# A change to a kernel

A Trainium2 kernel in Tile for eight cores. Each change is traced through the code before it is run; then its result is given, and at the end why.

## The inputs

From the reference program:

~~~python
kernel_name = 'mk_adj_ffn_d1_adj_r2_e5c3f9'
~~~

The reference program's inputs, by name, type and shape, before any split over the cores:

~~~text
x: bfloat16 [2048, 512]
adj: bfloat16 [2048, 2048]
L0_gnn_W_seq: bfloat16 [512, 512]
L0_gnn_a1: bfloat16 [32]
L0_gnn_a2: bfloat16 [32]
L0_gnn_W_out: bfloat16 [512, 512]
L0_gnn_b_out: bfloat16 [512]
L0_ffn_router_w: bfloat16 [512, 8]
L0_ffn_w1: bfloat16 [8, 512, 2048]
L0_ffn_w2: bfloat16 [8, 2048, 512]
~~~

## The kernel

This version passes the check below.

~~~python
import numpy as np
import ml_dtypes
import concourse.bass as bass
from concourse import mybir
A = mybir.AluOpType
AF = mybir.ActivationFunctionType
AX = mybir.AxisListType
BF = mybir.dt.bfloat16
F32 = mybir.dt.float32
F16 = mybir.dt.float16
I32 = mybir.dt.int32
G8 = [list(range(8))]
R8 = ("core_a", "core_b", "hbm")
SAFE = 40.0
H, DH, D, N, F, E, C = 16, 32, 512, 2048, 2048, 8, 256
NA = 6
ND = 6
NP = 4
NB = ND + NP
PW = 33
VO, WO, NO, DO = 0, H * PW, H * PW + 2 * NB, H * PW + 2 * NB + 2 * NA
MW = DO + NA * PW
def input_shard_spec():
    return {
        "x": (R8, None),
        "adj": (R8, None),
        "L0_ffn_w1": (R8, None, None),
        "L0_ffn_w2": (R8, None, None),
    }
def _consts():
    p = np.arange(128)
    ident = np.eye(128)
    bmask = np.zeros((128, 4, 2, H))
    for c in range(4):
        for q in range(4):
            bmask[32 * q : 32 * q + 32, c, :, 4 * c + q] = 1.0
    tri_incl = (p[:, None] <= p[None, :]).astype(np.float64)
    tri_str = (p[:, None] < p[None, :]).astype(np.float64)
    ones = np.ones((128, 128))
    iota = np.tile(np.arange(128)[None, :], (128, 1))
    tok = np.zeros((128, 16, 2))
    for k in range(16):
        r, t = divmod(k, 2)
        tok[:, k, 0] = r * 256 - 4096
        tok[:, k, 1] = 2 * p + t
    t1 = np.concatenate([ident, bmask.reshape(128, 128), np.tile(np.eye(32), (4, 1))], axis=1)
    t2 = np.concatenate([tri_incl, tri_str, ones, iota, iota + 1, tok.reshape(128, 32)], axis=1)
    esel = np.zeros((16, 16, 128))
    for h in range(16):
        esel[h, h, :] = 1.0
    bf = ml_dtypes.bfloat16
    return t1.astype(bf), t2.astype(bf), esel.reshape(16, 2048).astype(bf)
def kernel(tc, ins, outs):
    nc = tc.nc
    V, S, P, T = nc.vector, nc.scalar, nc.gpsimd, nc.tensor
    x, adj, out = ins["x"], ins["adj"], outs[0]
    t1_np, t2_np, esel_np = _consts()
    t1_d = nc.inline_tensor(t1_np, name="ctable1")
    t2_d = nc.inline_tensor(t2_np, name="ctable2")
    esel_d = nc.inline_tensor(esel_np, name="cesel")
    RW = D + 4
    x1n_all_d = nc.dram_tensor("x1n_all", [N, RW // 2], F32)
    with (
        tc.sbuf_pool(name="main", bufs=1) as sb,
        tc.sbuf_pool(name="work", bufs=2) as wk,
        tc.psum_pool(name="psJ", bufs=1) as pj,
    ):
        at_cm = tc.sbuf_pool(name="att", bufs=1)
        at = at_cm.__enter__()
        xs = sb.tile([128, 2, D], BF, name="xs")
        nc.sync.dma_start(out=xs[:], in_=x[:, :].rearrange("(p t) f -> p t f", t=2))
        ct1 = sb.tile([128, 288], BF, name="ct1")
        nc.sync.dma_start(out=ct1[:], in_=t1_d[:, :])
        ident = ct1[:, 0:128]
        bmask = ct1[:, 128:256].rearrange("p (c w h) -> p c w h", c=4, w=2)
        mod32 = ct1[:, 256:288]
        wseq = [at.tile([128, D], BF, name=f"wseq{k}") for k in range(4)]
        for k in range(4):
            nc.sync.dma_start(out=wseq[k][:], in_=ins["L0_gnn_W_seq"][k * 128 : (k + 1) * 128, :])
        avec = at.tile([128, 2, DH], BF, name="avec")
        for w, nm in enumerate(("L0_gnn_a1", "L0_gnn_a2")):
            nc.sync.dma_start(out=avec[:, w], in_=ins[nm][:].partition_broadcast(128))
        adjn = [at.tile([128, N], BF, name=f"adjn{t}") for t in range(2)]
        for t in range(2):
            nc.sync.dma_start(out=adjn[t][:], in_=adj[:, :].rearrange("(p t) j -> p t j", t=2)[:, t])
        esel = at.tile([16, 16, 128], BF, name="esel")
        nc.sync.dma_start(out=esel[:], in_=esel_d[:, :].rearrange("k (h p) -> k h p", h=16))
        ct2 = sb.tile([128, 672], BF, name="ct2")
        nc.sync.dma_start(out=ct2[:], in_=t2_d[:, :])
        tri_i, tri_s, ones = ct2[:, 0:128], ct2[:, 128:256], ct2[:, 256:384]
        iota, iota1, tokc = ct2[:, 384:512], ct2[:, 512:640], ct2[:, 640:672]
        rw = sb.tile([128, 4, E + 1], BF, name="rw")
        nc.sync.dma_start(out=rw[:, :, 0:E], in_=ins["L0_ffn_router_w"][:, :].rearrange("(k p) e -> p k e", p=128))
        bout = sb.tile([1, D], BF, name="bout")
        nc.sync.dma_start(out=bout[:], in_=ins["L0_gnn_b_out"][:].unsqueeze(0))
        mine = [at.tile([128, MW // 2], F32, name=f"mine{t}") for t in range(2)]
        every = [at.tile([128, 8, MW // 2], F32, name=f"every{t}") for t in range(2)]
        def send(cc, sem, out_ap, in_ap, repeat=None, rearrange=None):
            inc = cc.remote_dma_broadcast_einops(out_ap, in_ap, remote_sem=sem, repeat=repeat, rearrange=rearrange)
            trigger = cc.last_trigger
            cc.wait_inc(sem, inc, acquire=[out_ap])
            return trigger
        def group(outs_, stream):
            return tc.collective(replica_groups=G8, shared_outs=outs_, sems=len(outs_), stream=stream)
        def after(later, earlier):
            tc.add_manual_dep(later.ins, earlier.ins.name, mybir.DependencyInfo(
                mybir.DependencyClass.NoSync, mybir.DependencyReason.SCHED_ONLY), reason="issue order on one engine")
        def order(*ops):
            for later, earlier in zip(ops[1:], ops):
                after(later, earlier)
        P.memset(rw[:, :, E : E + 1], 1.0)
        wz = sb.tile([128, 256], BF, name="wz")
        P.memset(wz[:], 0.0)
        spare = pj.tile([128, 512], F32, name="spare")
        def warm(n, rhs, behind=None):
            for _ in range(n):
                op = T.matmul(spare[:, 256:512], wz[:, 0:128], rhs, start=True, stop=True)
                if behind is not None:
                    after(op, behind)
            return op
        warm(16, wz[:])
        dummy = sb.tile([128, 1], F32, name="dummy")
        V.memset(dummy[:], 0.0)
        S.activation(dummy[:], dummy[:], AF.Exp)
        mhalf = sb.tile([128, 1], F32, name="mhalf")
        V.memset(mhalf[:], -0.5)
        def row_stats(src, mv, rs, t, marks=None):
            st = wk.tile([128, 6], F32, name="bnst")
            V.bn_stats(st[:], src)
            V.bn_aggr(mv[:, t], st[:])
            op = V.tensor_scalar(mv[:, t, 1:2], mv[:, t, 1:2], 1e-5, None, A.add)
            if marks is not None:
                marks.append(op)
            P.tensor_tensor(rs[:, t : t + 1], mv[:, t, 1:2], mhalf[:], A.pow)
        mv1 = sb.tile([128, 2, 2], F32, name="mv1")
        rs1 = sb.tile([128, 2], F32, name="rs1")
        score = at.tile([128, 2, 2 * H], F32, name="score")
        sclip = at.tile([128, 2, 2 * H], F32, name="sclip")
        s2m = at.tile([128, 2, H + 1], F32, name="s2m")
        s2all = at.tile([128, 8, 2, H + 1], F32, name="s2all")
        xc = at.tile([128, 2, D], BF, name="xc")
        for t in range(2):
            row_stats(xs[:, t], mv1, rs1, t)
            V.tensor_scalar(xc[:, t], xs[:, t], mv1[:, t, 0:1], None, A.subtract)
        acf = at.tile([128, 2], F32, name="acf")
        bd = at.tile([128, 4, 2, H], BF, name="bd")
        asel = at.tile([128, 2, DH], F32, name="asel")
        V.tensor_tensor(asel[:], avec[:], mod32.unsqueeze(1).broadcast_to([128, 2, DH]), A.mult)
        V.tensor_reduce(acf[:], asel[:], AX.X, A.add)
        for w in range(2):
            V.tensor_scalar(bd[:, :, w], bmask[:, :, w], acf[:, w : w + 1], None, A.mult)
        wT = at.tile([128, 4, 4, 128], BF, name="wT")
        wa = at.tile([128, 4, 2 * H], BF, name="wa")
        u = at.tile([128, 2, H], BF, name="u")
        brs = at.tile([128, 2, H], F32, name="brs")
        winv = at.tile([128, 2, NA], F32, name="winv")
        xcT = at.tile([128, 4, 256], BF, name="xcT")
        uT = at.tile([16, 256], BF, name="uT")
        diag = at.tile([128, 2, NA, 128], BF, name="diag")
        U = at.tile([128, NB, 256], BF, name="U")
        adjT = at.tile([128, 16, 256], BF, name="adjT")
        ident16 = sb.tile([128, 128], F16, name="ident16")
        P.tensor_copy(ident16[:], ident)
        ncr = sb.tile([128, E], F32, name="ncr")
        with tc.psum_pool(name="psA", bufs=3) as pa:
            for t in range(2):
                pt = pa.tile([128, 4, 128], BF, name="ptA")
                for k in range(4):
                    T.transpose(pt[:, k], xc[:, t, k * 128 : (k + 1) * 128], ident)
                V.tensor_copy(xcT[:, :, t * 128 : (t + 1) * 128], pt[:])
            pwa = pa.tile([128, 4, 2 * H], F32, name="psm", bufs=2)
            for k in range(4):
                pt = pa.tile([128, 4, 128], BF, name="ptA")
                for c in range(4):
                    T.transpose(pt[:, c], wseq[k][:, c * 128 : (c + 1) * 128], ident)
                S.copy(wT[:, k], pt[:])
                for c in range(4):
                    T.matmul(pwa[:, k], wT[:, k, c], bd[:, c].rearrange("p w h -> p (w h)"), start=(c == 0), stop=(c == 3))
            deg = sb.tile([128, 2], F32, name="deg")
            iso = sb.tile([128, 2], F32, name="iso")
            junk2 = at.tile([128, N], BF, name="junk2", bufs=1)
            junk = at.tile([128, N], BF, name="junk", bufs=1)
            V.tensor_scalar(junk[:], adjn[0][:], 1.0, 0.0, A.mult, A.add, accum_out=deg[:, 0:1])
            S.activation(junk2[:], adjn[1][:], AF.Copy, accum_out=deg[:, 1:2])
            fixes = []
            for t in range(2):
                V.tensor_scalar(iso[:, t : t + 1], deg[:, t : t + 1], 0.0, None, A.is_equal)
                fixes.append(V.tensor_scalar(adjn[t][:], adjn[t][:], iso[:, t : t + 1], None, A.max))
            wa_copy = V.tensor_copy(wa[:], pwa[:])
            after(wa_copy, fixes[0])
            ag_cm = group([e[:] for e in every], "values")
            ag = ag_cm.__enter__()
            for t in range(2):
                psc = pa.tile([128, 2 * H], F32, name="psm", bufs=2)
                pseq = pa.tile([128, D], F32, name="pseq", bufs=2)
                for k in range(4):
                    T.matmul(psc[:], xcT[:, k, t * 128 : (t + 1) * 128], wa[:, k], start=(k == 0), stop=(k == 3))
                for k in range(4):
                    T.matmul(pseq[:], xcT[:, k, t * 128 : (t + 1) * 128], wseq[k][:], start=(k == 0), stop=(k == 3))
                m = mine[t][:].bitcast(BF)
                vv = m[:, VO : VO + H * PW].rearrange("p (h c) -> p h c", c=PW)
                V.tensor_scalar(score[:, t], psc[:], rs1[:, t : t + 1], None, A.mult)
                V.tensor_scalar(sclip[:, t], score[:, t], SAFE, -SAFE, A.min, A.max)
                S.activation(vv[:, :, DH], sclip[:, t, H : 2 * H], AF.Exp)
                S.activation(winv[:, t], sclip[:, t, H : H + NA], AF.Exp, scale=-0.8)
                S.activation(m[:, WO:NO].rearrange("p (h two) -> p h two", two=2),
                             sclip[:, t, H + NA :].unsqueeze(2).broadcast_to([128, NB, 2]), AF.Exp, scale=-0.8)
                S.activation(u[:, t], sclip[:, t, 0:H], AF.Exp, scale=0.8)
                V.tensor_scalar(brs[:, t], vv[:, :, DH], rs1[:, t : t + 1], None, A.mult)
                V.tensor_scalar(m[:, NO:DO].bitcast(F32), winv[:, t], -1.0, None, A.mult)
                V.tensor_tensor(vv[:, :, 0:DH], pseq[:].rearrange("p (h d) -> p h d", d=DH),
                                brs[:, t].unsqueeze(2).broadcast_to([128, H, DH]), A.mult)
                last_v = V.tensor_tensor(
                    m[:, DO:].rearrange("p (h c) -> p h c", c=PW), vv[:, 0:NA, :],
                    winv[:, t].unsqueeze(2).broadcast_to([128, NA, PW]), A.mult)
                send(ag, ag.sems[t], every[t][:], mine[t][:], repeat="R p f -> S p R f")
            ag_cm.__exit__(None, None, None)
            after(fixes[1], last_v)
            P.tensor_copy(s2m[:, :, 0:H], score[:, :, H:])
            sabs = at.tile([128, 2, 2 * H], F32, name="sabs")
            P.tensor_scalar(sabs[:], score[:], -1.0, None, A.mult)
            after(V.tensor_tensor(sabs[:], sabs[:], score[:], A.max), last_v)
            V.tensor_reduce(s2m[:, :, H], sabs[:], AX.X, A.max)
            with group([s2all[:].rearrange("p r t c -> p r (t c)")], "scores") as cc:
                send(cc, cc.sems[0], s2all[:].rearrange("p r t c -> p r (t c)"), s2m[:].rearrange("p t c -> p (t c)"),
                     repeat="R p f -> S p R f")
            put = pa.tile([16, 256], BF, name="psm", bufs=2)
            for t in range(2):
                T.transpose(put[:, t * 128 : (t + 1) * 128], u[:, t], ident)
            V.tensor_copy(uT[:], put[:])
            P.tensor_tensor(diag[:], ident.unsqueeze(1).unsqueeze(1).broadcast_to([128, 2, NA, 128]),
                            u[:, :, 0:NA].unsqueeze(3).broadcast_to([128, 2, NA, 128]), A.mult)
            adjn_j = [a[:].rearrange("p (r q s) -> p r s q", r=8, s=2) for a in adjn]
            for kk in range(NB // 2):
                pu = pa.tile([128, 2, 256], F32, name="pseq", bufs=2)
                for q in range(2):
                    T.matmul(pu[:, q], esel[:, NA + 2 * kk + q, :], uT[:], start=True, stop=True)
                S.copy(U[:, 2 * kk : 2 * kk + 2], pu[:])
            def transpose_adj(s, pool):
                for t in range(2):
                    for r0 in (0, 4):
                        if pool is None:
                            pt = spare[:, 0:256].bitcast(BF).rearrange("p (q f) -> p q f", q=4)
                        else:
                            pt = pool.tile([128, 4, 128], BF, name="ptA")[:]
                        for q in range(4):
                            T.transpose(pt[:, q], adjn_j[t][:, r0 + q, s], ident)
                        k0 = 8 * s + r0
                        (S.copy if t == 0 else V.tensor_copy)(adjT[:, k0 : k0 + 4, t * 128 : (t + 1) * 128], pt)
            transpose_adj(0, pa)
        smax = at.tile([128, 1], F32, name="smax")
        sflag = at.tile([128, 1], BF, name="sflag")
        flag = at.tile([1, 1], I32, name="flag")
        wout = sb.tile([128, 4, D], BF, name="wout")
        w1s = sb.tile([128, 4, F], BF, name="w1s")
        w2s = sb.tile([128, 16, D], BF, name="w2s")
        for w in (wout, w1s, w2s):
            P.tensor_copy(w[:, 0, 0:1], every[1][:, 7, 0:1].bitcast(BF)[:, 0:1])
        nc.sync.dma_start(out=wout[:], in_=ins["L0_gnn_W_out"][:, :].rearrange("(k p) f -> p k f", p=128))
        w1d = ins["L0_ffn_w1"][0].rearrange("(k p) f -> p k f", p=128)
        nc.sync.dma_start(out=w1s[:], in_=w1d)
        nc.sync.dma_start(out=w2s[:], in_=ins["L0_ffn_w2"][0].rearrange("(k p) f -> p k f", p=128))
        xsT = [sb.tile([128, 4, 128], BF, name=f"xsT{t}") for t in range(2)]
        hid = [sb.tile([128, D], F16, name=f"hid{t}") for t in range(2)]
        with tc.psum_pool(name="psX", bufs=3) as px, tc.psum_pool(name="psB", bufs=1) as pb:
            transpose_adj(1, None)
            acc = [[pb.tile([128, 8, PW], F32, name=f"acc{t}{g}") for g in range(2)] for t in range(2)]
            for kk in range(16):
                s, r = divmod(kk, 8)
                first, last = kk == 0, kk == 15
                ev = every[s][:, r].bitcast(BF)
                vk = ev[:, VO : VO + H * PW].rearrange("p (h c) -> p h c", c=PW)
                w2k = ev[:, WO:NO].rearrange("p (h two) -> p h two", two=2)
                nwk = ev[:, NO:DO].bitcast(F32)
                wA = at.tile([128, NA, 256], BF, name="wA", bufs=3)
                wD = at.tile([128, ND, 256], BF, name="wD", bufs=3)
                wP = at.tile([128, NP, 256], BF, name="wP", bufs=3)
                for g in range(NA // 2):
                    xp = px.tile([128, 2, 256], F32, name="xp")
                    for t in range(2):
                        T.matmul(xp[:, :, t * 128 : (t + 1) * 128], adjn_j[t][:, r, s], diag[:, t, 2 * g : 2 * g + 2],
                                 start=True, stop=True)
                    for q in range(2):
                        h = 2 * g + q
                        S.activation(wA[:, h], xp[:, q], AF.Relu, bias=nwk[:, h : h + 1])
                for eng, w, h0, n in ((P, wP, ND, NP), (V, wD, 0, ND)):
                    V.tensor_tensor(
                        w[:].rearrange("p h (i two) -> p h i two", two=2),
                        U[:, h0 : h0 + n].rearrange("p h (i two) -> p h i two", two=2),
                        w2k[:, h0 : h0 + n].unsqueeze(2).broadcast_to([128, n, 128, 2]), A.max)
                    mask_op = eng.tensor_tensor(w[:], w[:], adjT[:, kk].unsqueeze(1).broadcast_to([128, n, 256]), A.mult)
                for t in range(2):
                    sl = slice(t * 128, (t + 1) * 128)
                    T.matmul(acc[t][0][:, 0:NA], adjT[:, kk, sl], ev[:, DO:], start=first, stop=False)
                    for h in range(H):
                        w = wA[:, h] if h < NA else (wD[:, h - NA] if h < NA + ND else wP[:, h - NA - ND])
                        pv_op = T.matmul(acc[t][h // 8][:, h % 8], w[:, sl], vk[:, h],
                                 start=first and h == 8, stop=last and h % 8 == 7)
                if kk == 8:
                    flag_in = V.tensor_reduce(smax[:], s2all[:].rearrange("p r t c -> p (r t) c")[:, :, H], AX.X, A.max)
                    after(flag_in, mask_op)
                    V.tensor_scalar(sflag[:], smax[:], SAFE, None, A.is_gt)
                if kk == 10:
                    after(T.matmul(spare[0:1, 0:1], sflag[:], ones[:, 0:1], start=True, stop=True), pv_op)
                    V.tensor_copy(flag[:], spare[0:1, 0:1])
                if kk == 12:
                    unsafe = nc.values_load(flag[0:1, 0:1], min_val=0, max_val=128)
                if kk in (4, 6):
                    t = (kk - 4) // 2
                    pt = spare[:, 0:256].bitcast(BF).rearrange("p (q f) -> p q f", q=4)
                    for q in range(4):
                        tr = T.transpose(pt[:, q], xs[:, t, q * 128 : (q + 1) * 128], ident)
                        if q == 0:
                            after(tr, pv_op)
                    S.copy(xsT[t][:], pt)
                if kk == 7:
                    for q in range(4):
                        tr = T.matmul(spare[:, 256 : 256 + E], ones, rw[:, q, 0:E], start=(q == 0), stop=(q == 3))
                        if q == 0:
                            after(tr, pv_op)
                    after(V.tensor_scalar(ncr[:], spare[:, 256 : 256 + E], -1.0 / D, None, A.mult), mask_op)
                if kk == 14:
                    warm(8, wA[:, NA - 1], pv_op)
            with tc.If(unsafe > 0, preferred_fallthrough_block=False):
                s2_d = nc.dram_tensor("s2_row", [8, 128, 2], F32)
                with tc.sbuf_pool(name="fb", bufs=1) as fb:
                    for t in range(2):
                        for g in range(2):
                            V.memset(acc[t][g][:, :, DH], 1.0)
                    for g in range(2):
                        with tc.For_i(0, 8) as hh:
                            h = hh + 8 * g
                            s2h = fb.tile([128, 8, 2], F32, name="s2h")
                            V.tensor_copy(s2h[:].unsqueeze(3), s2all[:, :, :, bass.ds(h, 1)])
                            nc.sync.dma_start(out=s2_d[:, :, :].rearrange("r p s -> p r s"), in_=s2h[:])
                            s2b = fb.tile([128, N], F32, name="s2b")
                            nc.sync.dma_start(out=s2b[:], in_=s2_d[:, :, :].rearrange("r p s -> (r p s)").partition_broadcast(128))
                            vh = fb.tile([128, 2, 8, DH], BF, name="vh")
                            rb = fb.tile([128, 8], F32, name="rb")
                            for s in range(2):
                                ev = every[s][:].bitcast(BF)[:, :, bass.ds(h * PW, PW)]
                                V.reciprocal(rb[:], ev[:, :, DH])
                                V.tensor_tensor(vh[:, s], ev[:, :, 0:DH], rb[:].unsqueeze(2).broadcast_to([128, 8, DH]), A.mult)
                            for t in range(2):
                                sc = fb.tile([128, N], F32, name="sc")
                                lk = fb.tile([128, N], F32, name="lk")
                                pr = fb.tile([128, N], BF, name="pr")
                                prT = fb.tile([128, 16, 128], BF, name="prT")
                                mxr = fb.tile([128, 1], F32, name="mxr")
                                den = fb.tile([128, 1], F32, name="den")
                                V.tensor_scalar(sc[:], s2b[:], score[:, t, bass.ds(h, 1)], None, A.add)
                                V.scalar_tensor_tensor(lk[:], sc[:], 0.2, sc[:], A.mult, A.max)
                                V.tensor_scalar(sc[:], adjn[t][:], -1.0, 65500.0, A.add, A.mult)
                                V.tensor_tensor(lk[:], lk[:], sc[:], A.add)
                                V.tensor_reduce(mxr[:], lk[:], AX.X, A.max)
                                V.tensor_scalar(mxr[:], mxr[:], -1.0, None, A.mult)
                                S.activation(pr[:], lk[:], AF.Exp, bias=mxr[:], accum_out=den[:])
                                prj = pr[:].rearrange("p (r q s) -> p s r q", r=8, s=2)
                                for gg in range(4):
                                    ptp = px.tile([128, 2, 256], F32, name="xp")[:, 0].bitcast(BF).rearrange("p (q f) -> p q f", q=4)
                                    for q in range(4):
                                        T.transpose(ptp[:, q], prj[:, gg // 2, 4 * (gg % 2) + q], ident)
                                    V.tensor_copy(prT[:, 4 * gg : 4 * gg + 4], ptp)
                                pv = px.tile([128, 2, 256], F32, name="xp")[:, 0, 0:DH]
                                for k in range(16):
                                    T.matmul(pv, prT[:, k], vh[:, k // 8, k % 8], start=(k == 0), stop=(k == 15))
                                V.reciprocal(den[:], den[:])
                                V.tensor_scalar(acc[t][g][:, bass.ds(hh, 1), 0:DH], pv.unsqueeze(1), den[:], None, A.mult)
            for t in range(2):
                for g in range(2):
                    rec = wk.tile([128, 8], F32, name="rec")
                    V.reciprocal(rec[:], acc[t][g][:, :, DH])
                    V.tensor_tensor(hid[t][:, g * 256 : (g + 1) * 256].rearrange("p (h d) -> p h d", d=DH),
                                    acc[t][g][:, :, 0:DH], rec[:].unsqueeze(2).broadcast_to([128, 8, DH]), A.mult)
        at_cm.__exit__(None, None, None)
        po_cm = tc.sbuf_pool(name="post", bufs=1, reuse_waits="tile")
        po = po_cm.__enter__()
        mv2 = sb.tile([128, 2, 2], F32, name="mv2")
        rs2 = sb.tile([128, 2], F32, name="rs2")
        lg = sb.tile([128, 2, E], F32, name="lg")
        x1b = [sb.tile([128, D], BF, name=f"x1b{t}") for t in range(2)]
        x1n = [sb.tile([128, RW // 2], F32, name=f"x1n{t}") for t in range(2)]
        x1all = [po.tile([128, 8, D], BF, name=f"x1all{t}") for t in range(2)]
        oh = sb.tile([128, E, 2], BF, name="oh")
        gt = sb.tile([128, E, 2], BF, name="gt")
        rt = sb.tile([128, 8, 2], BF, name="rt")
        gr = sb.tile([128, 8, 2], BF, name="gr")
        x1n_rows = x1n_all_d[:, :].rearrange("(R p t) f -> t p R f", R=8, t=2)
        with tc.psum_pool(name="psC", bufs=2, reuse_waits="tile") as pc:
            ag_cm = group([x1n_rows[0], rt[:], x1n_rows[1], gr[:]], "rows")
            ag = ag_cm.__enter__()
            ebs, pzs, hidTs = [], [], []
            for t in range(2):
                pz = pc.tile([128, D], F32, name="pz")
                pzs.append(pz)
                hidTs.append(wk.tile([128, 4, 128], F16, name="hidT"))
            def turn(t, behind):
                for q in range(2):
                    pt = pc.tile([128, 2, 128], F16, name="ptH", bufs=3)
                    for k in (2 * q, 2 * q + 1):
                        tr = T.transpose(pt[:, k % 2], hid[t][:, k * 128 : (k + 1) * 128], ident16[:])
                        after(tr, behind)
                        behind = tr
                    if t == 0:
                        S.copy(hidTs[t][:, 2 * q : 2 * q + 2], pt[:])
                    else:
                        V.tensor_copy(hidTs[t][:, 2 * q : 2 * q + 2], pt[:])
                return tr
            def bias(t, behind):
                op = T.matmul(pzs[t][:], ones[0:1, :], bout[:], start=True, stop=False)
                after(op, behind)
                return op
            def proj(t, ks, behind):
                for k in ks:
                    op = T.matmul(pzs[t][:], hidTs[t][:, k], wout[:, k], start=False, stop=(k == 3))
                    after(op, behind)
                return op
            op = turn(0, pv_op)
            op = proj(0, (0, 1), bias(0, op))
            op = bias(1, proj(0, (2, 3), turn(1, op)))
            op = warm(5, wz[:], proj(1, range(4), op))
            pls = []
            for t in range(2):
                pl = pc.tile([128, E + 1], F32, name="pl")
                for k in range(4):
                    after(T.matmul(pl[:], xsT[t][:, k], rw[:, k], start=(k == 0), stop=False), op)
                pls.append(pl)
            elus = []
            for t in range(2):
                pz = pzs[t]
                ez = wk.tile([128, D], F32, name="ez")
                eb = wk.tile([128, D], F16, name="eb")
                S.activation(ez[:], pz[:], AF.Relu, scale=-1.0)
                S.activation(ez[:], ez[:], AF.Exp, scale=-1.0)
                elus.append(V.scalar_tensor_tensor(eb[:], ez[:], -1.0, pz[:], A.add, A.max))
                ebs.append(eb)
            def stats(t):
                st = wk.tile([128, 6], F32, name="bnst")
                ops = [
                    V.tensor_tensor(x1b[t][:], ebs[t][:], xs[:, t], A.add),
                    V.bn_stats(st[:], x1b[t][:]),
                    V.bn_aggr(mv2[:, t], st[:]),
                    V.tensor_scalar(mv2[:, t, 1:2], mv2[:, t, 1:2], 1e-5, None, A.add),
                ]
                P.tensor_tensor(rs2[:, t : t + 1], mv2[:, t, 1:2], mhalf[:], A.pow)
                return ops
            def normed(t):
                return [
                    V.tensor_copy(x1n[t][:, D // 2 : D // 2 + 1], mv2[:, t, 0:1]),
                    V.tensor_scalar(x1n[t][:, 0 : D // 2].bitcast(BF), x1b[t][:], mv2[:, t, 0:1], rs2[:, t : t + 1], A.subtract, A.mult),
                    V.reciprocal(x1n[t][:, D // 2 + 1 : D // 2 + 2], rs2[:, t : t + 1]),
                ]
            def logits(t):
                pt2 = pc.tile([128, 4, 128], F16, name="ptH", bufs=3)
                for k in range(4):
                    T.transpose(pt2[:, k], ebs[t][:, k * 128 : (k + 1) * 128], ident16[:])
                ebT = wk.tile([128, 4, 128], F16, name="ebT")
                S.copy(ebT[:], pt2[:])
                for k in range(4):
                    T.matmul(pls[t][:], ebT[:, k], rw[:, k], start=False, stop=(k == 3))
                sums = sb.tile([128, 1], F32, name=f"sums{t}")
                return [
                    V.tensor_copy(sums[:], pls[t][:, E : E + 1]),
                    V.scalar_tensor_tensor(lg[:, t], ncr[:], sums[:], pls[t][:, 0:E], A.mult, A.add),
                ]
            st0, lg0, no0 = stats(0), logits(0), normed(0)
            trig_t0 = send(ag, ag.sems[0], x1n_rows[0], x1n[0][:], repeat="R p f -> S p R f")
            lg1, st1 = logits(1), stats(1)
            order(*st0, elus[1], no0[0], no0[1], no0[2], st1[0], st1[1], *lg0, st1[2], *lg1, st1[3])
            mx = sb.tile([128, 2], F32, name="mx")
            cand = sb.tile([128, 2, E], F32, name="cand")
            first_i = sb.tile([128, 2], F32, name="first_i")
            iob = iota[:, 0:E].unsqueeze(1).broadcast_to([128, 2, E])
            mx_op = V.tensor_reduce(mx[:], lg[:], AX.X, A.max)
            after(mx_op, st1[3])
            V.tensor_tensor(cand[:], lg[:], mx[:].unsqueeze(2).broadcast_to([128, 2, E]), A.is_lt)
            V.scalar_tensor_tensor(cand[:], cand[:], 100.0, iob, A.mult, A.add)
            V.tensor_reduce(first_i[:], cand[:], AX.X, A.min)
            oh_op = V.tensor_tensor(oh[:].rearrange("p e t -> p t e"), iob,
                                    first_i[:].unsqueeze(2).broadcast_to([128, 2, E]), A.is_equal)
            trig_oh = send(ag, ag.sems[1], rt[:], oh[:], rearrange="R p S f -> S p R f")
            no1 = normed(1)
            order(oh_op, no1[1], no1[2], no1[0])
            trig_t1 = send(ag, ag.sems[2], x1n_rows[1], x1n[1][:], repeat="R p f -> S p R f")
            tc.declare_no_dep(trig_t1.ins, trig_t0.ins, reason="the two exchanges write different rows")
            nmx = sb.tile([128, 2], F32, name="nmx")
            es = sb.tile([128, 2], F32, name="es")
            ejunk = sb.tile([128, 2, E], F32, name="ejunk")
            nmx_op = V.scalar_tensor_tensor(nmx[:], mx[:], -1.0, rs2[:], A.mult, A.mult)
            after(nmx_op, no1[0])
            for t in range(2):
                S.activation(ejunk[:, t], lg[:, t], AF.Exp, bias=nmx[:, t : t + 1], scale=rs2[:, t : t + 1],
                             accum_out=es[:, t : t + 1])
            gate = sb.tile([128, 2], F32, name="gate")
            V.reciprocal(gate[:], es[:])
            V.tensor_copy(gt[:], gate[:].unsqueeze(1).broadcast_to([128, E, 2]))
            trig_gate = send(ag, ag.sems[3], gr[:], gt[:], rearrange="R p S f -> S p R f")
            ag_cm.__exit__(None, None, None)
            S.activation(dummy[:], es[:, 0:1], AF.Gelu_apprx_tanh)
            V.scalar_tensor_tensor(x1b[0][:, 0:1], rt[:, 0, 0:1], 0.0, x1b[0][:, 0:1], A.mult, A.add)
            with group([x1all[0][:]], "residual0") as cc:
                send(cc, cc.sems[0], x1all[0][:], x1b[0][:], repeat="R p f -> S p R f")
            pair = sb.tile([128, 8], BF, name="pair")
            V.tensor_tensor(pair[:], rt[:, :, 0], rt[:, :, 1], A.add)
            ppos = pc.tile([128, 8, 2], F32, name="pl")
            for t in range(2):
                T.matmul(ppos[:, :, t], tri_i, rt[:, :, 0], start=(t == 0), stop=False)
                T.matmul(ppos[:, :, t], tri_s if t == 0 else tri_i, rt[:, :, 1], start=False, stop=False)
            for d in range(1, 8):
                T.matmul(ppos[:, d:8, :], ones, pair[:, 0 : 8 - d].unsqueeze(2).broadcast_to([128, 8 - d, 2]),
                         start=False, stop=(d == 7))
            slot = sb.tile([128, 16], F32, name="slot")
            upper = sb.tile([128, 16], F32, name="upper")
            row2 = sb.tile([128, 16, 2], BF, name="row2")
            V.tensor_tensor(slot[:].rearrange("p (r t) -> p r t", t=2), rt[:], ppos[:], A.mult)
            V.tensor_scalar(upper[:], slot[:], 128.5, None, A.is_ge)
            V.scalar_tensor_tensor(row2[:], upper[:].unsqueeze(2).broadcast_to([128, 16, 2]), -128.0,
                                   slot[:].unsqueeze(2).broadcast_to([128, 16, 2]), A.mult, A.add)
            perm = po.tile([128, 16, 128], BF, name="perm")
            tk = tokc.rearrange("p (k c) -> p k c", c=2)
            ext = sb.tile([128, 16, 2, 2], BF, name="ext")
            extg = sb.tile([128, 16, 2], BF, name="extg")
            ub = upper[:].unsqueeze(2).broadcast_to([128, 16, 2])
            P.tensor_tensor(ext[:, :, 1], tk, ub, A.mult)
            P.tensor_tensor(ext[:, :, 0], tk, ext[:, :, 1], A.subtract)
            for eng, k, n in ((V, 0, 4), (V, 4, 4), (V, 8, 5), (V, 13, 3)):
                eng.tensor_tensor(
                    perm[:, k : k + n].rearrange("p k (c two) -> p k c two", two=2),
                    iota1.rearrange("p (c two) -> p c two", two=2).unsqueeze(1).broadcast_to([128, n, 64, 2]),
                    row2[:, k : k + n].unsqueeze(2).broadcast_to([128, n, 64, 2]), A.is_equal)
            pidx = pc.tile([128, 2], F32, name="pl")
            for k in range(16):
                for v in range(2):
                    T.matmul(pidx[:], perm[:, k], ext[:, k, :, v], start=(k == 0 and v == 0), stop=(k == 15 and v == 1))
            idx = sb.tile([128, 2], I32, name="idx")
            V.tensor_scalar(idx[:], pidx[:], 4096.0, None, A.add)
            xg = [po.tile([128, RW // 2], F32, name=f"xg{c}") for c in range(2)]
            for c in range(2):
                P.memset(xg[c][:], 0.0)
            gath = []
            for c in range(2):
                gath.append(P.indirect_dma_start(
                    out=xg[c][:], out_offset=None, in_=x1n_all_d[:, :],
                    in_offset=bass.IndirectOffsetOnAxis(ap=idx[:, c : c + 1], axis=0),
                    bounds_check=N - 1, oob_is_err=False))
            idx_all = sb.tile([128, 8, 2], I32, name="idx_all")
            with group([idx_all[:]], "index") as cc:
                after(send(cc, cc.sems[0], idx_all[:], idx[:], repeat="R p f -> S p R f"), gath[1])
            after(trig_gate, gath[1])
            warm(20, perm[:, 14:16].rearrange("p k c -> p (k c)"))
            gsl = sb.tile([128, 2], F32, name="gsl")
        scat, xgT_ops, x1g_ops = [], [], []
        yall = [po.tile([128, 8, D], BF, name=f"yall{c}") for c in range(2)]
        with tc.psum_pool(name="psD", bufs=2, reuse_waits="tile") as pd:
            xgT = [po.tile([128, 4, 128], BF, name=f"xgT{c}") for c in range(2)]
            grk = gr[:].rearrange("p r t -> p (r t)")
            V.tensor_tensor(extg[:, :, 1], grk, upper[:], A.mult)
            V.tensor_tensor(extg[:, :, 0], grk, extg[:, :, 1], A.subtract)
            pgt = pd.tile([128, 2], F32, name="ptD", bufs=3)
            for c in range(2):
                pt = pd.tile([128, 4, 128], BF, name="ptD", bufs=3)
                for k in range(4):
                    tr = T.transpose(pt[:, k], xg[c][:, k * 64 : (k + 1) * 64].bitcast(BF), ident)
                    if c == 1:
                        after(tr, pg)
                xgT_ops.append(V.tensor_copy(xgT[c][:], pt[:]))
                if c == 0:
                    for k in range(16):
                        pg = T.matmul(pgt[:], perm[:, k], extg[:, k], start=(k == 0), stop=(k == 15))
                        after(pg, tr)
            V.tensor_copy(gsl[:], pgt[:])
            gone = sb.tile([128, 1], F32, name="gone")
            landed = P.memset(gone[:], 0.0)
            order(gath[1], landed, P.tensor_copy(gone[:], mhalf[:]), P.tensor_copy(x1b[1][:, 0:1], x1b[1][:, 0:1]))
            with group([x1all[1][:]], "residual1") as cc:
                send(cc, cc.sems[0], x1all[1][:], x1b[1][:], repeat="R p f -> S p R f")
            after(P.tensor_copy(x1all[0][:, 0, 0:1], x1all[0][:, 0, 0:1]), landed)
            for t in range(2):
                nc.sync.dma_start(out=out[:, :].rearrange("(R p t) f -> t p R f", R=8, t=2)[t], in_=x1all[t][:])
            ag_cm = group([yall[c][:, :, g * 256 : (g + 1) * 256] for c in range(2) for g in range(2)], "expert")
            ag = ag_cm.__enter__()
            for c in range(2):
                hT = po.tile([128, 16, 128], BF, name=f"hT{c}")
                for f in range(0, 16, 4):
                    ph = pd.tile([128, 4, 128], F32, name="ph", bufs=2)
                    for q in range(4):
                        for k in range(4):
                            T.matmul(ph[:, q], w1s[:, k, (f + q) * 128 : (f + q + 1) * 128], xgT[c][:, k],
                                     start=(k == 0), stop=(k == 3))
                    S.activation(hT[:, f : f + 4], ph[:], AF.Gelu_apprx_tanh)
                x1g = po.tile([128, D], BF, name=f"x1g{c}")
                x1g_op = V.tensor_scalar(x1g[:], xg[c][:, 0 : D // 2].bitcast(BF), xg[c][:, D // 2 + 1 : D // 2 + 2],
                                xg[c][:, D // 2 : D // 2 + 1], A.mult, A.add)
                after(x1g_op, xgT_ops[1])
                yo = [po.tile([128, 256], BF, name=f"yo{c}{g}") for g in range(2)]
                nosync = mybir.DependencyInfo(mybir.DependencyClass.NoSync, mybir.DependencyReason.SCHED_ONLY)
                why = "part of the first scatters are issued ahead of the second exchange"
                hold = None
                for g in range(2):
                    cs = slice(g * 256, (g + 1) * 256)
                    py = pd.tile([128, 256], F32, name="py")
                    for f in range(16):
                        T.matmul(py[:], hT[:, f], w2s[:, f, cs], start=(f == 0), stop=(f == 15))
                    V.scalar_tensor_tensor(yo[g][:], py[:], gsl[:, c : c + 1], x1g[:, cs], A.mult, A.add)
                    if c == 1:
                        for pr in (scat[3 + g :4 + g]):
                            hold = P.tensor_copy(yo[g][:, 0:1], yo[g][:, 0:1])
                            tc.add_manual_dep(hold.ins, pr.ins.name, nosync, reason=why)
                    send(ag, ag.sems[2 * c + g], yall[c][:, :, cs], yo[g][:], repeat="R p f -> S p R f")
                for cc_, r in ([(0, r) for r in range(4)] if c == 0 else [(0, r) for r in range(4, 8)] + [(1, r) for r in range(8)]):
                    sc = P.indirect_dma_start(
                        out=out[:, :], out_offset=bass.IndirectOffsetOnAxis(ap=idx_all[:, r, cc_ : cc_ + 1], axis=0),
                        in_=yall[cc_][:, r], in_offset=None, bounds_check=N - 1, oob_is_err=False)
                    if hold is not None:
                        tc.add_manual_dep(sc.ins, hold.ins.name, nosync, reason=why)
                    for pr in scat:
                        tc.declare_no_dep(sc.ins, pr.ins, reason="scattered rows are disjoint")
                    scat.append(sc)
            ag_cm.__exit__(None, None, None)
        po_cm.__exit__(None, None, None)
~~~

## The check

Each version is built for the chip and then run in the instruction-level simulator with its race detector on. The run must end, and the outputs must be finite and agree with the reference within bounds. A version can fail by a data race, a semaphore race, a deadlock, NaN or inf, wrong values, a read of memory that it has not written, or a refusal by the build. The simulator fills memory that was never written with NaN and refuses most reads of bytes that still belong to an earlier tile. Tile gives a tile its slot at its first write; tiles of one tag take their slots in the order in which the code first writes them, while other ready work may be reordered; a deadlock over slots is found when the kernel is built.

## Change 1, to the kernel above

~~~diff
--- before.py
+++ after.py
@@ -375,11 +375,11 @@
         at_cm.__exit__(None, None, None)
         po_cm = tc.sbuf_pool(name="post", bufs=1, reuse_waits="tile")
         po = po_cm.__enter__()
-        mv2 = sb.tile([128, 2, 2], F32, name="mv2")
-        rs2 = sb.tile([128, 2], F32, name="rs2")
         lg = sb.tile([128, 2, E], F32, name="lg")
         x1b = [sb.tile([128, D], BF, name=f"x1b{t}") for t in range(2)]
         x1n = [sb.tile([128, RW // 2], F32, name=f"x1n{t}") for t in range(2)]
+        mean2 = [w[:, D // 2 : D // 2 + 1] for w in x1n]
+        rs2 = [w[:, D // 2 + 1 : D // 2 + 2] for w in x1n]
         x1all = [po.tile([128, 8, D], BF, name=f"x1all{t}") for t in range(2)]
         oh = sb.tile([128, E, 2], BF, name="oh")
         gt = sb.tile([128, E, 2], BF, name="gt")
@@ -439,17 +439,13 @@
                 ops = [
                     V.tensor_tensor(x1b[t][:], ebs[t][:], xs[:, t], A.add),
                     V.bn_stats(st[:], x1b[t][:]),
-                    V.bn_aggr(mv2[:, t], st[:]),
-                    V.tensor_scalar(mv2[:, t, 1:2], mv2[:, t, 1:2], 1e-5, None, A.add),
+                    V.bn_aggr(x1n[t][:, D // 2 : RW // 2 ], st[:]),
+                    V.tensor_scalar(rs2[t], rs2[t], 1e-5, None, A.add),
                 ]
-                P.tensor_tensor(rs2[:, t : t + 1], mv2[:, t, 1:2], mhalf[:], A.pow)
+                P.tensor_tensor(rs2[t], rs2[t], mhalf[:], A.pow)
                 return ops
             def normed(t):
-                return [
-                    V.tensor_copy(x1n[t][:, D // 2 : D // 2 + 1], mv2[:, t, 0:1]),
-                    V.tensor_scalar(x1n[t][:, 0 : D // 2].bitcast(BF), x1b[t][:], mv2[:, t, 0:1], rs2[:, t : t + 1], A.subtract, A.mult),
-                    V.reciprocal(x1n[t][:, D // 2 + 1 : D // 2 + 2], rs2[:, t : t + 1]),
-                ]
+                return V.tensor_scalar(x1n[t][:, 0 : D // 2].bitcast(BF), x1b[t][:], mean2[t], rs2[t], A.subtract, A.mult)
             def logits(t):
                 pt2 = pc.tile([128, 4, 128], F16, name="ptH", bufs=3)
                 for k in range(4):
@@ -466,7 +462,7 @@
             st0, lg0, no0 = stats(0), logits(0), normed(0)
             trig_t0 = send(ag, ag.sems[0], x1n_rows[0], x1n[0][:], repeat="R p f -> S p R f")
             lg1, st1 = logits(1), stats(1)
-            order(*st0, elus[1], no0[0], no0[1], no0[2], st1[0], st1[1], *lg0, st1[2], *lg1, st1[3])
+            order(*st0, elus[1], no0, st1[0], st1[1], *lg0, st1[2], *lg1, st1[3])
             mx = sb.tile([128, 2], F32, name="mx")
             cand = sb.tile([128, 2, E], F32, name="cand")
             first_i = sb.tile([128, 2], F32, name="first_i")
@@ -480,21 +476,20 @@
                                     first_i[:].unsqueeze(2).broadcast_to([128, 2, E]), A.is_equal)
             trig_oh = send(ag, ag.sems[1], rt[:], oh[:], rearrange="R p S f -> S p R f")
             no1 = normed(1)
-            order(oh_op, no1[1], no1[2], no1[0])
-            trig_t1 = send(ag, ag.sems[2], x1n_rows[1], x1n[1][:], repeat="R p f -> S p R f")
-            tc.declare_no_dep(trig_t1.ins, trig_t0.ins, reason="the two exchanges write different rows")
+            after(no1, oh_op)
             nmx = sb.tile([128, 2], F32, name="nmx")
             es = sb.tile([128, 2], F32, name="es")
             ejunk = sb.tile([128, 2, E], F32, name="ejunk")
-            nmx_op = V.scalar_tensor_tensor(nmx[:], mx[:], -1.0, rs2[:], A.mult, A.mult)
-            after(nmx_op, no1[0])
-            for t in range(2):
-                S.activation(ejunk[:, t], lg[:, t], AF.Exp, bias=nmx[:, t : t + 1], scale=rs2[:, t : t + 1],
+            for t in range(2):
+                after(V.scalar_tensor_tensor(nmx[:, t : t + 1], mx[:, t : t + 1], -1.0, rs2[t], A.mult, A.mult), no1)
+                S.activation(ejunk[:, t], lg[:, t], AF.Exp, bias=nmx[:, t : t + 1], scale=rs2[t],
                              accum_out=es[:, t : t + 1])
             gate = sb.tile([128, 2], F32, name="gate")
             V.reciprocal(gate[:], es[:])
             V.tensor_copy(gt[:], gate[:].unsqueeze(1).broadcast_to([128, E, 2]))
             trig_gate = send(ag, ag.sems[3], gr[:], gt[:], rearrange="R p S f -> S p R f")
+            trig_t1 = send(ag, ag.sems[2], x1n_rows[1], x1n[1][:], repeat="R p f -> S p R f")
+            tc.declare_no_dep(trig_t1.ins, trig_t0.ins, reason="the two exchanges write different rows")
             ag_cm.__exit__(None, None, None)
             S.activation(dummy[:], es[:, 0:1], AF.Gelu_apprx_tanh)
             V.scalar_tensor_tensor(x1b[0][:, 0:1], rt[:, 0, 0:1], 0.0, x1b[0][:, 0:1], A.mult, A.add)
@@ -555,7 +550,7 @@
             xgT = [po.tile([128, 4, 128], BF, name=f"xgT{c}") for c in range(2)]
             grk = gr[:].rearrange("p r t -> p (r t)")
             V.tensor_tensor(extg[:, :, 1], grk, upper[:], A.mult)
-            V.tensor_tensor(extg[:, :, 0], grk, extg[:, :, 1], A.subtract)
+            eg = V.tensor_tensor(extg[:, :, 0], grk, extg[:, :, 1], A.subtract)
             pgt = pd.tile([128, 2], F32, name="ptD", bufs=3)
             for c in range(2):
                 pt = pd.tile([128, 4, 128], BF, name="ptD", bufs=3)
@@ -565,6 +560,7 @@
                         after(tr, pg)
                 xgT_ops.append(V.tensor_copy(xgT[c][:], pt[:]))
                 if c == 0:
+                    after(xgT_ops[0], eg)
                     for k in range(16):
                         pg = T.matmul(pgt[:], perm[:, k], extg[:, k], start=(k == 0), stop=(k == 15))
                         after(pg, tr)
@@ -585,12 +581,14 @@
                     ph = pd.tile([128, 4, 128], F32, name="ph", bufs=2)
                     for q in range(4):
                         for k in range(4):
-                            T.matmul(ph[:, q], w1s[:, k, (f + q) * 128 : (f + q + 1) * 128], xgT[c][:, k],
-                                     start=(k == 0), stop=(k == 3))
+                            g1 = T.matmul(ph[:, q], w1s[:, k, (f + q) * 128 : (f + q + 1) * 128], xgT[c][:, k],
+                                      start=(k == 0), stop=(k == 3))
+                        if c == 0 and f == 0:
+                            after(g1, pg)
                     S.activation(hT[:, f : f + 4], ph[:], AF.Gelu_apprx_tanh)
                 x1g = po.tile([128, D], BF, name=f"x1g{c}")
                 x1g_op = V.tensor_scalar(x1g[:], xg[c][:, 0 : D // 2].bitcast(BF), xg[c][:, D // 2 + 1 : D // 2 + 2],
-                                xg[c][:, D // 2 : D // 2 + 1], A.mult, A.add)
+                                xg[c][:, D // 2 : D // 2 + 1], A.divide, A.add)
                 after(x1g_op, xgT_ops[1])
                 yo = [po.tile([128, 256], BF, name=f"yo{c}{g}") for g in range(2)]
                 nosync = mybir.DependencyInfo(mybir.DependencyClass.NoSync, mybir.DependencyReason.SCHED_ONLY)
~~~

### Trace

1. The hunks, in order.
- Allocation: tiles `mv2` and `rs2` go. `mean2[t]` and `rs2[t]` become views of `x1n[t]`, columns 256 and 257. D // 2 = 256, RW = 516, RW // 2 = 258.
- `stats`: `bn_aggr` writes `x1n[t][:, 256:258]`; add and pow work in place on column 257; the pow is on GpSimd.
- `normed`: one `tensor_scalar` remains; the mean copy and the reciprocal go.
- `order(...)` for t = 0: `no0` is a single op.
- `no1`, `nmx`, `trig_t1`: `after(no1, oh_op)`; `nmx` is computed per column; the row-1 send moves behind the gate send.
- Expert stage: `eg` named, `after(xgT_ops[0], eg)`.
- First matmul group: `after(g1, pg)` at c == 0, f == 0.
- `x1g`: `A.mult` becomes `A.divide`.

2. Value semantics. Before, column 257 held 1/rs2, the standard deviation, and `x1g` was normed * std + mean. Now column 257 holds (var + 1e-5)^(-0.5) = rs2 and `x1g` is normed / rs2 + mean. These agree. For a gathered row whose slot matches no token, `xg` is memset to 0.0 and stays so if the index is out of bounds. Could that give 0/0?

3. Following the padded slots. `pidx` sums `ext`, whose token value is r*256 - 4096 + 2p + t. A filled slot gives a value in -4096..-2049, or, after +4096, 0..2047. An empty slot has `pidx` = 0, so idx = 4096, beyond `bounds_check=N - 1`; with `oob_is_err=False` the row is skipped. So an empty slot's `xg[c]` row keeps the zeros of `P.memset(xg[c][:], 0.0)`.

4. Are there empty slots? Capacity is C = 256 per expert: c = 0, 1 with 128 slots each, and `upper` splits at 128.5. With N = 2048 tokens and E = 8 experts the mean load is exactly 256. Top-1 routing by argmax of random logits never splits exactly evenly in practice; an expert with fewer than 256 tokens leaves empty slots at its end, on the cores that hold those experts. The constants `bounds_check` and the memset exist for that case.

5. The value on an empty row. `V.tensor_scalar(x1g[:], xg[c][:, 0:256].bitcast(BF), xg[c][:, 257:258], xg[c][:, 256:257], A.divide, A.add)` computes 0.0 / 0.0 + 0.0. That is NaN in IEEE arithmetic. Before, it was 0 * 0 + 0 = 0. The Trainium skill does not say what the divide gives at 0/0, only that VectorE computes in fp32 and has an iterative divide; NaN is what fp32 division gives.

6. Does the NaN reach an output? `yo[g] = py * gsl + x1g`: for an empty row `py` is finite (gelu(0) = 0, so 0), `gsl` is 0, and NaN is added. `yo[g]` is broadcast to `yall`, then scattered by `idx_all`, where the empty row has idx 4096 and is dropped. So `out` itself never receives the row. Forecast option E names "on the way". The simulator fills memory that was never written with NaN; whether it also objects to a computed NaN read by `P.tensor_copy(yo...)` or by the DMA of `yo` is not stated. This is the open point; the other places follow.

7. `bn_aggr` into `x1n[t][:, 256:258]`: two fp32 columns, mean then variance, same layout as `mv2[:, t]`. `x1n[t]` is an `sb` tile with its first write here. Legal. `normed` writes columns 0:256 reading 256 and 257: disjoint bytes, pointer scalars both fp32, same tile. The send of `x1n[0][:]` then reads 258 columns, all written: 0:256 by `normed`, 256 and 257 by `bn_aggr` and the pow.

8. Ordering on `rs2`: the GpSimd pow follows the VectorE add through tile dependencies, and `normed` reads after the pow by the same tracking. Later reads of `rs2[t]` by `nmx` and the Exp `scale=rs2[t]` are reads of a tile being sent by DMA: reads with reads. Nothing writes `x1n` after `normed`, so no race against the DMA.

9. `order(*st0, elus[1], no0, ...)`: `no0` depends on the GpSimd pow after `st0[3]`; `elus[1]` lies between; no backward edge. `lg0` uses `ncr`, `sums`, `pls[0]`. `after(mx_op, st1[3])`, then `oh_op`, `no1`, `nmx`: linear. `no1` needs only the pow for t = 1, behind `st1[3]`. No cycle.

10. `nmx` columns: for t = 0 and 1, [128, 1] each, `scalar_tensor_tensor` with in1 = `rs2[t]`, fp32. Activation reads bias `nmx[:, t:t+1]`. `mx` is written earlier by `mx_op`. All written first.

11. `trig_t1` after `trig_gate`: sems are chosen by index, `sems[2]` against `x1n_rows[1]` and `sems[3]` against `gr`; this pairing is unchanged and holds on all cores. `after(trig_gate, gath[1])` now asks that the gate trigger come behind the gathers on one engine, while `trig_t1` is traced after `trig_gate`. The gathers read `x1n_all_d`, both rows, so `gath[1]` must wait for the arrival by `sems[2]`, sent by `trig_t1` on every core.

12. Could `trig_t1` be queued behind `trig_gate`? Then `gath[1]` waits for `trig_t1`, `trig_t1` for `trig_gate`, `trig_gate` for `gath[1]`: a cycle. The edge from `trig_t1` to `trig_gate` needs a dependency between them: `trig_t1` touches `x1n_rows[1]` and `x1n[1]`, `trig_gate` touches `gr` and `gt`; no shared bytes. The passing kernel had to write `declare_no_dep(trig_t1, trig_t0)`, which concerns the one DRAM tensor; `gr` is an `sb` tile. The scheduler may therefore issue `trig_t1` earlier, since other ready work may be reordered. In the passing code the gate trigger was likewise traced before, yet issued after, later-traced gathers. So nothing printed closes the cycle.

13. `after(xgT_ops[0], eg)`: both VectorE; `eg` needs `gr`, i.e. every core's `trig_gate`, which follows local gathers. `xgT_ops[0]` needs the transposes of `xg[0]`. `eg` does not need `xgT`. `ptD` has 3 bufs: `pgt` plus two `pt`. The first `pt` is released by `xgT_ops[0]`; no cycle. `after(g1, pg)`: `g1` at q = 0..3, last k, orders behind the `pgt` matmuls; `pg` after `tr` of c = 0, and the c = 1 transposes after `pg`; `g1` is independent of them. No cycle.

14. Returning to step 6. Nothing in the code masks the row before `yo`: the `A.divide` meets zero on each unfilled slot, and `gsl` does not multiply `x1g`. The transfer of `yo` carries NaN to all cores, and only the bounds check at the final scatter drops it. Whether the run objects depends on what the simulator's finiteness check covers; the statement that unwritten memory is filled with NaN suggests NaN reads are watched.

15. Weighing. The certain event is 0/0 on any core whose expert has an empty slot, which an uneven routing makes nearly unavoidable. The result does not enter `out`, so a check of outputs alone would pass; a check on the way fails with NaN. The moved trigger forms no proven cycle. The forecast is NaN on the way, with a real chance of passing if only outputs are looked at.

Verdict before the run: it produces NaN or inf (chance of passing: 30 in 100).

### Result

The version deadlocked.

~~~text
concourse.bass_interp.DeadlockException: Deadlock detected!
Core 0, ins I-1791, InstRemoteDMABroadcastHostgenTriggerAnt from kernel.py::99 deadlocked waiting for instruction I-1875, InstDMACopy from kernel.py::537 to start in instruction I-1791
Core 0, ins I-1792, InstRemoteWaitInc from kernel.py::101 deadlocked waiting for instruction I-1791, InstRemoteDMABroadcastHostgenTriggerAnt from kernel.py::99 to complete in instruction I-1792
Core 0, ins I-1793, InstRemoteDMABroadcastHostgenTriggerAnt from kernel.py::99 deadlocked waiting for instruction I-1792, InstRemoteWaitInc from kernel.py::101 to start in instruction I-1793
Core 0, ins I-1794, InstRemoteWaitInc from kernel.py::101 deadlocked waiting for instruction I-1793, InstRemoteDMABroadcastHostgenTriggerAnt from kernel.py::99 to complete in instruction I-1794
Core 0, ins I-1872, InstDMACopy from kernel.py::537 deadlocked waiting for instruction I-1793, InstRemoteDMABroadcastHostgenTriggerAnt from kernel.py::99 to complete in instruction I-1872
Core 0, ins I-1872, InstDMACopy from kernel.py::537 deadlocked waiting for instruction I-1794, InstRemoteWaitInc from kernel.py::101 to complete in instruction I-1872
Core 0, ins I-1875, InstDMACopy from kernel.py::537 deadlocked waiting for instruction I-1793, InstRemoteDMABroadcastHostgenTriggerAnt from kernel.py::99 to complete in instruction I-1875
Core 0, ins I-1875, InstDMACopy from kernel.py::537 deadlocked waiting for instruction I-1794, InstRemoteWaitInc from kernel.py::101 to complete in instruction I-1875
Core 0, ins I-1880, InstRemoteDMABroadcastHostgenTriggerAnt from kernel.py::99 deadlocked waiting for instruction I-1875, InstDMACopy from kernels/ti
~~~

## Trying a fix

Step 12 draws this cycle but dismisses the link that the message confirms. I-1791 is the gate trigger: `after(trig_gate, gath[1])` makes it wait for gather I-1875. Its wait declaration I-1792 follows it, and I-1793, the row-1 trigger now traced next, waits for I-1792. Both gathers, I-1872 and I-1875, need the rows announced by I-1793 and I-1794. The change's move of `trig_t1` below `trig_gate` set this off: distinct buffers do not free sends of one collective from their traced order. I-1880's line is cut; it is likely the index send, behind the same gather. The row-1 send must precede the gate send. Directly before it suffices, keeps the send after the gate arithmetic, and leaves the hold on the gate trigger intact.

~~~diff
--- before.py
+++ after.py
@@ -488,7 +488,7 @@
             V.reciprocal(gate[:], es[:])
             V.tensor_copy(gt[:], gate[:].unsqueeze(1).broadcast_to([128, E, 2]))
-            trig_gate = send(ag, ag.sems[3], gr[:], gt[:], rearrange="R p S f -> S p R f")
             trig_t1 = send(ag, ag.sems[2], x1n_rows[1], x1n[1][:], repeat="R p f -> S p R f")
             tc.declare_no_dep(trig_t1.ins, trig_t0.ins, reason="the two exchanges write different rows")
+            trig_gate = send(ag, ag.sems[3], gr[:], gt[:], rearrange="R p S f -> S p R f")
             ag_cm.__exit__(None, None, None)
             S.activation(dummy[:], es[:, 0:1], AF.Gelu_apprx_tanh)
~~~

The order becomes rows 0, one-hot, rows 1, gate, as in the passing kernel, so the gathers need only sends ahead of the held gate trigger and the cycle opens. No tile or semaphore is added. The hidden risk is 0/0 in `x1g` on empty slots: the bounds check drops those rows before `out`, so it fails only if NaN is refused on the way. No cycle was found through the other edges, so passing is more likely. Chance of passing: 72 in 100.

The patched version stopped with an error in the simulator.

~~~text
concourse.bass_interp.WorkerFailure: Worker process crashed during simulation: 1 (exit code 1), 3 (exit code 1), 4 (exit code 1), 5 (exit code 1), 6 (exit code 1), 7 (exit code 1), 8 (exit code 1)
Worker 1 raised NotImplementedError: DVE TensorScalarPtr wait:S[DMASW0_88]>=16 out=[dt.bfloat16@x1g0_2031_set:[[512, 128], [1, 512]]] in=[dt.bfloat16@xg0_1866_set:[[516, 128], [1, 512]], dt.float32@xg0_1866_set+257:[[258, 128], [1, 1]], dt.float32@xg0_1866_set+256:[[258, 128], [1, 1]]] op0=AluOpType.divide reverse0=False op1=AluOpType.add reverse1=False apply_transpose=False is_tensor_scalar_addr=False is_scalar_tensor_tensor=False is_tensor_tensor_scan=False negate_second_output=False  update:S[DVE_88]++1 layer=timed_kernel: divide has no VectorE implementation on trn2 (neuron-cc rejects it); [cut]
(The other workers' errors are in this exception's `raised`, and on stderr.)
~~~

### A second try, on top of the first

The first cause and patch held: the deadlock is gone, and worker 1 now stops at a fault it hid. The message names a TensorScalarPtr writing `x1g0` from `xg0`, with columns 257 and 256 as scalars and op0 divide, and says that VectorE has no divide on trn2. The change's `A.divide` in `x1g_op` set it off; no other printed line uses it. Column 257 now carries rs2, and the exchange leaves before its last local use, so the receiver must invert it. `V.reciprocal` into a small tile, then `A.mult`, supplies that. On an unfilled slot the zero fill would give 1/0 and then 0 times infinity, the NaN of step 5. Filling `xg` with 1.0 makes that scalar 1; such a row's index 4096 is still dropped by the bounds check.

~~~diff
--- before.py
+++ after.py
@@ -532,5 +532,5 @@
             xg = [po.tile([128, RW // 2], F32, name=f"xg{c}") for c in range(2)]
             for c in range(2):
-                P.memset(xg[c][:], 0.0)
+                P.memset(xg[c][:], 1.0)
             gath = []
             for c in range(2):
@@ -588,6 +588,9 @@
                     S.activation(hT[:, f : f + 4], ph[:], AF.Gelu_apprx_tanh)
                 x1g = po.tile([128, D], BF, name=f"x1g{c}")
-                x1g_op = V.tensor_scalar(x1g[:], xg[c][:, 0 : D // 2].bitcast(BF), xg[c][:, D // 2 + 1 : D // 2 + 2],
-                                xg[c][:, D // 2 : D // 2 + 1], A.divide, A.add)
+                std = sb.tile([128, 1], F32, name=f"std{c}")
+                std_op = V.reciprocal(std[:], xg[c][:, D // 2 + 1 : D // 2 + 2])
+                after(std_op, xgT_ops[1])
+                x1g_op = V.tensor_scalar(x1g[:], xg[c][:, 0 : D // 2].bitcast(BF), std[:],
+                                xg[c][:, D // 2 : D // 2 + 1], A.mult, A.add)
                 after(x1g_op, xgT_ops[1])
                 yo = [po.tile([128, 256], BF, name=f"yo{c}{g}") for g in range(2)]
~~~

The tensor op returns to the multiply and add of the passing kernel, with 1/rs2 as scalar. Two one-column tiles replace the removed `mv2` and `rs2`, so space should hold. In empty rows 1.0 read as BF gives zeros and ones, so the expert's product stays finite and `gsl` is 0 there. The remaining risk is an order or race fault later in the run, which the crash may have hidden. Chance of passing: 86 in 100.

The patched version passed the check.

The pass confirms that the multiply by a reciprocal is accepted; the patched version was not run on a chip. Both faults are cured. Given up are the place of `trig_t1` behind the gate send and the single-op divide; the send still comes later in the code than in the passing kernel, after the gate arithmetic. The 1.0 fill was not tested alone. "the exchange leaves before its last local use" holds for row 0 only, and "the receiver must invert it" is too strong: the sender could keep rs2 in a separate tile.

## Why change 1 failed

The deciding rule is that a send is ordered behind the wait declared just before it in the same collective, here `ag`. The message shows that edge. As called here, `cc.wait_inc` holds no engine when run, yet it still takes a place in the order. In the passing kernel `trig_t1` is traced before `trig_gate`, so that edge points the other way.

The second fault has its own rule: an ALU operation must exist on the engine that is asked for it, and VectorE on trn2 has no divide. The sender's reciprocal and the receiver's `A.mult` had kept the kernel clear of it.

On a chip. The build stops while the instructions are being ordered, so no program exists and nothing reaches a chip.

The trace in hindsight. Step 12 went wrong. It formed the exact cycle, then dismissed it with "no shared bytes" and "The scheduler may therefore issue `trig_t1` earlier", as if only overlapping buffers ordered two sends. Both calls pass the same `ag`, and the diff moves one behind the other within it: the place to look for an order not made by bytes. Its appeal to the passing kernel overlooked that `trig_t1` stood before `trig_gate` there. Step 11 says `after(trig_gate, gath[1])` "now asks"; that line is unchanged, and only the send moved. Step 15 repeats the error in "The moved trigger forms no proven cycle".

Steps 5, 14 and 15 ranked 0/0 first. The IEEE arithmetic is right for an empty slot, but the run never reached it: the deadlock came first, and behind it the divide itself was refused. Step 2 compared the formulas and step 5 took a hardware divide for granted; neither asked whether VectorE accepts `A.divide`. No run computed 0/0, so whether a NaN on the way would fail stays open. The patched version avoids it with the 1.0 fill.

To carry over. When a send is moved past another send of the same collective, add the edge from the earlier send's wait to the later send, then check it against every edge, from an `after` or from data, that holds the earlier one behind a reader of the later one's data. When a change swaps an operation for another, check that the engine has it before working out its values.
